# Ordering of the SP engine's skewed-ring copy DMAs against the PE's use of earlier blocks

A Trainium2 kernel in raw Bass, reviewed for correctness before it was run.

## The reference

~~~python
import numpy as np
import jax
import jax.numpy as jnp
def _softmax(x, axis=-1):
    return jax.nn.softmax(x, axis=axis)
def _gelu(x):
    return jax.nn.gelu(x, approximate=True)
def _silu(x):
    return jax.nn.silu(x)
def _sigmoid(x):
    return jax.nn.sigmoid(x)
def _layernorm(x, axis=-1, eps=1e-05):
    m = jnp.mean(x, axis=axis, keepdims=True)
    v = jnp.var(x, axis=axis, keepdims=True)
    return (x - m) / jnp.sqrt(v + eps)
def _scatter_add(tgt, idx, src, axis=0):
    return tgt.at[idx].add(src)
def _segment_sum(src, seg, n):
    return jax.ops.segment_sum(src, seg, n)
kernel_name = 'mk_gnn_resnorm_d4_gnn_r64_4beec7'
def setup_inputs(seed: int=0):
    np.random.seed(seed)
    _w = jnp.asarray
    def _rec_inputs():
        import jax
        import jax.numpy as jnp
        _gk = jax.random.key(seed)
        x = -0.000202 + 1 * jax.random.normal(jax.random.fold_in(_gk, 1), (100000, 64), jnp.float32)
        src = jax.random.randint(jax.random.fold_in(_gk, 2), (50000,), 0, 100000, jnp.int32)
        dst = jax.random.randint(jax.random.fold_in(_gk, 3), (50000,), 0, 100000, jnp.int32)
        _o = jnp.argsort(dst, stable=True)
        src = src[_o]
        dst = dst[_o]
        edge_attr_32 = 0.000216709 + 1.00012 * jax.random.normal(jax.random.fold_in(_gk, 12), (50000, 32), jnp.float32)
        return (x, src, dst, edge_attr_32)
    x, src, dst, edge_attr_32 = _rec_inputs()
    def _L0_gnn_setup():
        import jax, jax.numpy as jnp
        import numpy as np
        N_NODES = 100000
        N_EDGES = 25000
        def _mean_agg(h, src, dst, deg):
            summed = jax.ops.segment_sum(h[src], dst, num_segments=N_NODES)
            return summed / deg[:, None]
        def _sage_layer(h, src, dst, deg, w_self, w_neigh, b):
            h_neigh = _mean_agg(h, src, dst, deg)
            return jax.nn.relu(h @ w_self + h_neigh @ w_neigh + b)
        key = jax.random.key(seed)
        ks = jax.random.split(key, 10)
        feat = jax.random.normal(ks[0], (N_NODES, 64), dtype=jnp.float32)
        src = jax.random.randint(ks[1], (N_EDGES,), 0, N_NODES, dtype=jnp.int32)
        dst = jax.random.randint(ks[2], (N_EDGES,), 0, N_NODES, dtype=jnp.int32)
        def lin(k, din, dout):
            return jax.random.normal(k, (din, dout), dtype=jnp.float32) * (1.0 / np.sqrt(din))
        return {'feat': feat, 'src': src, 'dst': dst, 'ws0': lin(ks[3], 64, 128), 'wn0': lin(ks[4], 64, 128), 'b0': jnp.zeros((128,), jnp.float32), 'ws1': lin(ks[5], 128, 128), 'wn1': lin(ks[6], 128, 128), 'b1': jnp.zeros((128,), jnp.float32), 'ws2': lin(ks[7], 128, 64), 'wn2': lin(ks[8], 128, 64), 'b2': jnp.zeros((64,), jnp.float32)}
    _L0_gnn_all = _L0_gnn_setup()
    _L0_gnn_in = {k: v for k, v in _L0_gnn_all.items() if k in ('ws0', 'wn0', 'b0', 'ws1', 'wn1', 'b1', 'ws2', 'wn2', 'b2')}
    del _L0_gnn_all
    def _L1_gnn_setup():
        import jax, jax.numpy as jnp
        import numpy as np
        N_NODES = 100000
        def gcn_conv(x, W, b, src, dst, num_nodes):
            xw = x @ W
            loop = jnp.arange(num_nodes, dtype=src.dtype)
            s = jnp.concatenate([src, loop])
            d = jnp.concatenate([dst, loop])
            deg = jax.ops.segment_sum(jnp.ones_like(d, dtype=xw.dtype), d, num_segments=num_nodes)
            dis = jnp.where(deg > 0, jax.lax.rsqrt(deg), 0.0)
            norm = dis[s] * dis[d]
            msg = norm[:, None] * xw[s]
            out = jax.ops.segment_sum(msg, d, num_segments=num_nodes)
            return out + b
        key = jax.random.key(seed)
        k1, k2, k3, k4 = jax.random.split(key, 4)
        F, H, E = (64, 64, 1250000)
        x = jax.random.normal(k1, (N_NODES, F), dtype=jnp.float32)
        edge_index = jax.random.randint(k2, (2, E), 0, N_NODES, dtype=jnp.int64)
        W1 = jax.random.normal(k3, (F, H), dtype=jnp.float32) * (1.0 / np.sqrt(F))
        b1 = jnp.zeros((H,), dtype=jnp.float32)
        W2 = jax.random.normal(k4, (H, F), dtype=jnp.float32) * (1.0 / np.sqrt(H))
        b2 = jnp.zeros((F,), dtype=jnp.float32)
        return {'x': x, 'edge_index': edge_index, 'W1': W1, 'b1': b1, 'W2': W2, 'b2': b2}
    _L1_gnn_all = _L1_gnn_setup()
    _L1_gnn_in = {k: v for k, v in _L1_gnn_all.items() if k in ('W1', 'b1', 'W2', 'b2')}
    del _L1_gnn_all
    def _L2_gnn_setup():
        import jax, jax.numpy as jnp
        import numpy as np
        N_NODES = 100000
        N_EDGES = 25000
        DIM = 64
        key = jax.random.key(seed)
        k = jax.random.split(key, 6)
        x = jax.random.normal(k[0], (N_NODES, DIM), dtype=jnp.float32)
        edge_index = jax.random.randint(k[1], (2, N_EDGES), 0, N_NODES, dtype=jnp.int32)
        s = 1.0 / np.sqrt(DIM)
        W1 = jax.random.normal(k[2], (DIM, DIM), dtype=jnp.float32) * s
        b1 = jnp.zeros((DIM,), dtype=jnp.float32)
        W2 = jax.random.normal(k[3], (DIM, DIM), dtype=jnp.float32) * s
        b2 = jnp.zeros((DIM,), dtype=jnp.float32)
        return {'x': x, 'edge_index': edge_index, 'W1': W1, 'b1': b1, 'W2': W2, 'b2': b2}
    _L2_gnn_all = _L2_gnn_setup()
    _L2_gnn_in = {k: v for k, v in _L2_gnn_all.items() if k in ('W1', 'b1', 'W2', 'b2')}
    del _L2_gnn_all
    def _L3_gnn_setup():
        import jax, jax.numpy as jnp
        import numpy as np
        N_NODES = 50000
        N_EDGES = 12500
        D_NODE = 64
        D_EDGE = 32
        D_HID = 128
        def _mlp(x, W1, b1, W2, b2):
            return jax.nn.relu(x @ W1 + b1) @ W2 + b2
        key = jax.random.key(seed)
        ks = jax.random.split(key, 12)
        inp = {'nodes': jax.random.normal(ks[0], (N_NODES, D_NODE), dtype=jnp.float32), 'row': jax.random.randint(ks[1], (N_EDGES,), 0, N_NODES, dtype=jnp.int32), 'col': jax.random.randint(ks[2], (N_EDGES,), 0, N_NODES, dtype=jnp.int32), 'edge_features': jax.random.normal(ks[3], (N_EDGES, D_EDGE), dtype=jnp.float32)}
        d_in_msg = 2 * D_NODE + D_EDGE
        inp['mW1'] = jax.random.normal(ks[4], (d_in_msg, D_HID), dtype=jnp.float32) / np.sqrt(d_in_msg)
        inp['mb1'] = jnp.zeros((D_HID,), dtype=jnp.float32)
        inp['mW2'] = jax.random.normal(ks[5], (D_HID, D_NODE), dtype=jnp.float32) / np.sqrt(D_HID)
        inp['mb2'] = jnp.zeros((D_NODE,), dtype=jnp.float32)
        d_in_upd = 2 * D_NODE
        inp['uW1'] = jax.random.normal(ks[6], (d_in_upd, D_HID), dtype=jnp.float32) / np.sqrt(d_in_upd)
        inp['ub1'] = jnp.zeros((D_HID,), dtype=jnp.float32)
        inp['uW2'] = jax.random.normal(ks[7], (D_HID, D_NODE), dtype=jnp.float32) / np.sqrt(D_HID)
        inp['ub2'] = jnp.zeros((D_NODE,), dtype=jnp.float32)
        return inp
    _L3_gnn_all = _L3_gnn_setup()
    _L3_gnn_in = {k: v for k, v in _L3_gnn_all.items() if k in ('mW1', 'mb1', 'mW2', 'mb2', 'uW1', 'ub1', 'uW2', 'ub2')}
    del _L3_gnn_all
    return {'x': x, 'src': src, 'dst': dst, 'edge_attr_32': edge_attr_32, 'L0_gnn_ws0': _L0_gnn_in['ws0'], 'L0_gnn_wn0': _L0_gnn_in['wn0'], 'L0_gnn_b0': _L0_gnn_in['b0'], 'L0_gnn_ws1': _L0_gnn_in['ws1'], 'L0_gnn_wn1': _L0_gnn_in['wn1'], 'L0_gnn_b1': _L0_gnn_in['b1'], 'L0_gnn_ws2': _L0_gnn_in['ws2'], 'L0_gnn_wn2': _L0_gnn_in['wn2'], 'L0_gnn_b2': _L0_gnn_in['b2'], 'L1_gnn_W1': _L1_gnn_in['W1'], 'L1_gnn_b1': _L1_gnn_in['b1'], 'L1_gnn_W2': _L1_gnn_in['W2'], 'L1_gnn_b2': _L1_gnn_in['b2'], 'L2_gnn_W1': _L2_gnn_in['W1'], 'L2_gnn_b1': _L2_gnn_in['b1'], 'L2_gnn_W2': _L2_gnn_in['W2'], 'L2_gnn_b2': _L2_gnn_in['b2'], 'L3_gnn_mW1': _L3_gnn_in['mW1'], 'L3_gnn_mb1': _L3_gnn_in['mb1'], 'L3_gnn_mW2': _L3_gnn_in['mW2'], 'L3_gnn_mb2': _L3_gnn_in['mb2'], 'L3_gnn_uW1': _L3_gnn_in['uW1'], 'L3_gnn_ub1': _L3_gnn_in['ub1'], 'L3_gnn_uW2': _L3_gnn_in['uW2'], 'L3_gnn_ub2': _L3_gnn_in['ub2']}
def reference(x, src, dst, edge_attr_32, L0_gnn_ws0, L0_gnn_wn0, L0_gnn_b0, L0_gnn_ws1, L0_gnn_wn1, L0_gnn_b1, L0_gnn_ws2, L0_gnn_wn2, L0_gnn_b2, L1_gnn_W1, L1_gnn_b1, L1_gnn_W2, L1_gnn_b2, L2_gnn_W1, L2_gnn_b1, L2_gnn_W2, L2_gnn_b2, L3_gnn_mW1, L3_gnn_mb1, L3_gnn_mW2, L3_gnn_mb2, L3_gnn_uW1, L3_gnn_ub1, L3_gnn_uW2, L3_gnn_ub2):
    import jax
    import jax.numpy as jnp
    def _L0_gnn_ref(feat, src, dst, ws0, wn0, b0, ws1, wn1, b1, ws2, wn2, b2):
        import jax, jax.numpy as jnp
        import numpy as np
        N_NODES = 100000
        N_EDGES = 25000
        def _mean_agg(h, src, dst, deg):
            summed = jax.ops.segment_sum(h[src], dst, num_segments=N_NODES)
            return summed / deg[:, None]
        def _sage_layer(h, src, dst, deg, w_self, w_neigh, b):
            h_neigh = _mean_agg(h, src, dst, deg)
            return jax.nn.relu(h @ w_self + h_neigh @ w_neigh + b)
        deg_i = jax.ops.segment_sum(jnp.ones_like(dst, dtype=jnp.float32), dst, num_segments=N_NODES)
        deg = jnp.maximum(deg_i, 1.0)
        h = _sage_layer(feat, src, dst, deg, ws0, wn0, b0)
        h = _sage_layer(h, src, dst, deg, ws1, wn1, b1)
        h = _sage_layer(h, src, dst, deg, ws2, wn2, b2)
        return h
    def _L1_gnn_ref(x, edge_index, W1, b1, W2, b2):
        import jax, jax.numpy as jnp
        import numpy as np
        N_NODES = 100000
        def gcn_conv(x, W, b, src, dst, num_nodes):
            xw = x @ W
            loop = jnp.arange(num_nodes, dtype=src.dtype)
            s = jnp.concatenate([src, loop])
            d = jnp.concatenate([dst, loop])
            deg = jax.ops.segment_sum(jnp.ones_like(d, dtype=xw.dtype), d, num_segments=num_nodes)
            dis = jnp.where(deg > 0, jax.lax.rsqrt(deg), 0.0)
            norm = dis[s] * dis[d]
            msg = norm[:, None] * xw[s]
            out = jax.ops.segment_sum(msg, d, num_segments=num_nodes)
            return out + b
        src, dst = (edge_index[0], edge_index[1])
        h = gcn_conv(x, W1, b1, src, dst, N_NODES)
        h = jax.nn.relu(h)
        out = gcn_conv(h, W2, b2, src, dst, N_NODES)
        return out
    def _L2_gnn_ref(x, edge_index, W1, b1, W2, b2):
        import jax, jax.numpy as jnp
        import numpy as np
        N_NODES = 100000
        N_EDGES = 25000
        DIM = 64
        src, dst = (edge_index[0], edge_index[1])
        agg = jax.ops.segment_sum(x[src], dst, num_segments=N_NODES)
        h = x + agg
        h = jax.nn.relu(h @ W1 + b1) @ W2 + b2
        return x + jax.nn.relu(h)
    def _L3_gnn_ref(nodes, row, col, edge_features, mW1, mb1, mW2, mb2, uW1, ub1, uW2, ub2):
        import jax, jax.numpy as jnp
        import numpy as np
        N_NODES = 50000
        N_EDGES = 12500
        D_NODE = 64
        D_EDGE = 32
        D_HID = 128
        def _mlp(x, W1, b1, W2, b2):
            return jax.nn.relu(x @ W1 + b1) @ W2 + b2
        msg_in = jnp.concatenate([nodes[row], nodes[col], edge_features], axis=-1)
        messages = _mlp(msg_in, mW1, mb1, mW2, mb2)
        aggregated = jax.ops.segment_sum(messages, col, num_segments=nodes.shape[0])
        upd_in = jnp.concatenate([nodes, aggregated], axis=-1)
        return _mlp(upd_in, uW1, ub1, uW2, ub2)
    edge_index = jnp.stack([src, dst])
    x = _layernorm(x + _L0_gnn_ref(x, src, dst, L0_gnn_ws0, L0_gnn_wn0, L0_gnn_b0, L0_gnn_ws1, L0_gnn_wn1, L0_gnn_b1, L0_gnn_ws2, L0_gnn_wn2, L0_gnn_b2), axis=-1)
    x = _layernorm(x + _L1_gnn_ref(x, edge_index, L1_gnn_W1, L1_gnn_b1, L1_gnn_W2, L1_gnn_b2), axis=-1)
    x = _layernorm(x + _L2_gnn_ref(x, edge_index, L2_gnn_W1, L2_gnn_b1, L2_gnn_W2, L2_gnn_b2), axis=-1)
    x = _layernorm(x + _L3_gnn_ref(x, src, dst, edge_attr_32, L3_gnn_mW1, L3_gnn_mb1, L3_gnn_mW2, L3_gnn_mb2, L3_gnn_uW1, L3_gnn_ub1, L3_gnn_uW2, L3_gnn_ub2), axis=-1)
    return x
_drawn_inputs = setup_inputs
def setup_inputs(seed=0):
    import zlib
    import numpy as np
    out = dict(_drawn_inputs(seed))
    spreads = {'L0_gnn_b0': (0.0, 0.1),
     'L0_gnn_b1': (0.0, 0.1),
     'L0_gnn_b2': (0.0, 0.1),
     'L1_gnn_b1': (0.0, 0.1),
     'L1_gnn_b2': (0.0, 0.1),
     'L2_gnn_b1': (0.0, 0.432),
     'L2_gnn_b2': (0.0, 0.306),
     'L3_gnn_mb1': (0.0, 0.386),
     'L3_gnn_mb2': (0.0, 0.273),
     'L3_gnn_ub1': (0.0, 0.1),
     'L3_gnn_ub2': (0.0, 0.1)}
    factors = {}
    for name, (base, spread) in spreads.items():
        noise = np.random.default_rng([zlib.crc32(name.encode()), seed]).standard_normal(out[name].shape)
        drawn = base * np.exp(spread * noise) if base else spread * noise
        out[name] = jnp.asarray(drawn.astype(out[name].dtype))
    for name, factor in factors.items():
        out[name] = (out[name] * factor).astype(out[name].dtype)
    return out
~~~

## The kernel before

This version failed with a semaphore race:

~~~text
SemaphoreRace: SP (I-2265) increments semaphore 116:set0_16 from 145 to 161 and is not ordered after PE (I-5297)'s wait for it >= 145, which can be met by SP (I-2206) (incremented it to 17), SP (I-2207) (incremented it to 33), SP (I-2208) (incremented it to 49), SP (I-2209) (incremented it to 65), SP (I-2210) (incremented it to 81), SP (I-2211) (incremented it to 97), SP (I-2212) (incremented it to 113), SP (I-2213) (incremented it to 129), SP (I-2214) (incremented it to 145) and also by SP (I-2207) (incremented it to 33), SP (I-2208) (incremented it to 49), SP (I-2209) (incremented it to 65), SP (I-2210) (incremented it to 81), SP (I-2211) (incremented it to 97), SP (I-2212) (incremented it to 113), SP (I-2213) (incremented it to 129), SP (I-2214) (incremented it to 145) and this update: on hardware the wait may pass after either.
~~~

Parts that the change does not touch are left out, as marked.

~~~python
import concourse.bass as bass
from concourse import mybir
from contextlib import ExitStack
F32, BF16, I32, U8 = mybir.dt.float32, mybir.dt.bfloat16, mybir.dt.int32, mybir.dt.uint8
ALU = mybir.AluOpType
ACT = mybir.ActivationFunctionType
AX = mybir.AxisListType
P = 128
NT = 16
BN = P * NT
GT = 8
ET = 8
HT = 4
D = 64
H = 128
DE = 32
EPS = 1e-5
RB = 8
RING = RB * ET
IX = 4 * ET
SKEWS = 4
STEP = P // SKEWS
# ... lines 23 to 35 left out
def build(nc, z, a, out):
    ctx = ExitStack()
    NB = z.nb
    def sb(name, shape, dt=F32):
        return ctx.enter_context(nc.sbuf_tensor(name, shape, dt))
    def dram(name, shape, dt=F32):
        return nc.dram_tensor(name, shape, dt).ap()
    sets = [[ctx.enter_context(nc.semaphore(f"set{k}_{i}")) for i in range((78, 66)[k])] for k in range(2)]
    names, current = {}, [0]
    soft, base, first = {}, {}, [0]
    POOL_DMAS = ("wing0", "wing1", "rows0", "rows1", "pair0", "pair1", "g_rows", "g_old", "g_put")
    def kept(name):
        return f"{name}_{current[0]}" if name[0:2] == "g_" else name
    def S(name):
        if name in POOL_DMAS:
            key = kept(name)
            if key not in soft:
                soft[key] = ctx.enter_context(nc.semaphore(key))
# ... lines 54 to 111 left out
    ps_all = ctx.enter_context(nc.psum_tensor("ps_all", [P, 8 * 512], F32))
# ... lines 113 to 115 left out
    HOT = NT * P
    RING_D, RING_H = SKEWS * RING * (D + 1), RING * H
# ... lines 118 to 131 left out
    def setup():
        pro = ExitStack()
        def tb(name, shape, dt=F32):
            return pro.enter_context(nc.sbuf_tensor(name, shape, dt))
        E = z.etiles
# ... lines 137 to 148 left out
        CH = 8
# ... lines 150 to 167 left out
        NW = z.wide // P
        with nc.Block() as block:
            n_loads = [0]
            @block.sync
            def _(sp):
# ... lines 173 to 207 left out
                NR = z.tiles - NT
# ... lines 209 to 251 left out
            def _(ve):
# ... lines 253 to 257 left out
                V = nc.vector
# ... lines 259 to 299 left out
                C, INC, EXC, ENDS, A, B, CC, DD = range(8)
# ... lines 301 to 381 left out
    BIG = 1 << 22
    class General:
        def __init__(self, sums, width, table=None, direct=None):
            self.sums, self.width, self.table, self.direct = sums, width, table, direct
        def sync(self, sp):
            W = self.width
# ... lines 388 to 401 left out
        def gpsimd(self, pool):
            W = self.width
# ... lines 404 to 426 left out
        def vector(self, ve):
            W = self.width
            V = nc.vector
# ... lines 430 to 454 left out
        def tensor(self, pe):
            W = self.width
            if self.table is None and self.direct is None:
                pe.wait_ge(S("g_zero"), before(2))
            with pe.Fori(0, z.etiles) as k:
                pe.wait_ge(S("g_same"), now(k))
                pe.wait_ge(S("g_new"), before(k))
                if self.table is not None or self.direct is not None:
                    pe.wait_ge(S("g_rows" if self.direct is None else "g_direct"), landed("g_rows" if self.direct is None else "g_direct", k))
                pe.matmul(ps[0][:, 0:W], g_same[:, :], g_rows[:, 0:W], start=True, stop=True).then_inc(S("g_sum"), 1)
# ... lines 465 to 477 left out
    TURN = 4
# ... lines 479 to 485 left out
    def exists(m):
        return not isinstance(m, int) or m < NB
    def exists_before(m):
        return not isinstance(m, int) or m > 0
    def pre_of(q):
        return tmp[1][q][:, :]
# ... lines 492 to 497 left out
    LEAD = 3
    def gather_pool(pool, table, W, pitch, parts):
        def block(m, v, i, c):
            if v % 4 == 0:
                pool.wait_ge(S("ix"), landed("ix", c))
            if not isinstance(m, int) or m >= 2:
                pool.wait_ge(S(f"rows{v % 2}"), landed(f"rows{v % 2}", i - 1, ET))
            n = ET // len(parts)
            for k, summed in enumerate(parts):
                if not isinstance(m, int) or m >= LEAD:
                    pool.wait_ge(S(summed), before(m - (LEAD - 1)))
                gate(pool)
# ... lines 510 to 527 left out
    def one_hots(ve, m, q, at, pairs=False):
        V = nc.vector
# ... lines 530 to 547 left out
            skip_runtime_bounds_check_because="the table holds remainders by RING, and which of the skewed rings")[1]
            for k in ((0, 1) if pairs else (2,))]
    def sums(pe, tiles, out, W, at, places):
        first, n = tiles[0], len(places)
        def both(ap):
            return ap.rearrange("p (o w) -> p o w", o=1).to_broadcast([P, 2, W])
        for j in tiles:
            for k in range(n):
                rows = arena[:, bass.ds(places[k][j - first] * W, W)]
                wide = W == D and j % GT < GT - 1
                hot = hot_matrices(at, j // GT, True)[:, k, j % GT, :] if n == 2 else hot_matrices(at, j // GT)[:, j % GT, :]
                last = pe.matmul(out(j, 2) if wide else out(j, 1), hot,
                                 both(rows) if wide else rows, start=(k == 0), stop=(k == n - 1))
        return last
    def group(ap, q, W=D):
        return ap[:, q * GT * W:(q + 1) * GT * W]
    def tiles3(ap, W=D):
        return ap.rearrange("p (j w) -> p j w", w=W)
    def per_node(table, m, q):
        return table[:, bass.ds(m * NT + q * GT, GT)].unsqueeze(2).to_broadcast([P, GT, D])
    def row(b, W=D, n=GT):
        return b[:, :].unsqueeze(1).to_broadcast([P, n, W])
    def general_sums(u, W):
        return ring[:, u * NT * H:u * NT * H + NT * W]
    def norm_center(ve, m, pre, act_groups=()):
        V = nc.vector
        for q in range(2):
            ve.wait_ge(S(f"pre{q}"), now(m))
            V.tensor_reduce(stat[:, q, 0, :], tiles3(pre(q)), AX.X, ALU.add).then_inc(S(f"rs{q}"), 1)
        for q in range(2):
            ve.wait_ge(S(f"rs{q}"), now(m))
            if q in act_groups:
                ve.wait_ge(S(f"shift{q}"), before(m))
            V.tensor_scalar(stat[:, q, 1, :], stat[:, q, 0, :], -1.0 / D, None, ALU.mult).then_inc(S(f"nm{q}"), 1)
        for q in range(2):
            if q not in act_groups:
                ve.wait_ge(S(f"nm{q}"), now(m))
                V.tensor_tensor(tiles3(tmp[0][q][:, :]), tiles3(pre(q)),
                                stat[:, q, 1, :].unsqueeze(2).to_broadcast([P, GT, D]), ALU.add).then_inc(S(f"xc{q}"), 1)
    def norm_square(act, m, q, pre, by_act=False, adds=False):
        A = nc.scalar
        if by_act:
            act.wait_ge(S(f"nm{q}"), now(m))
            for j in range(GT):
                last = A.activation(store_a[1][:, (NT + q * GT + j) * D:(NT + q * GT + j + 1) * D], pre(q)[:, j * D:(j + 1) * D], ACT.Square,
                                    bias=stat[:, q, 1, j:j + 1], accum_out=stat[:, q, 2, j:j + 1])
            last.then_inc(S(f"vs{q}"), 1)
        elif adds:
            act.wait_ge(S(f"xc{q}"), now(m))
            act.wait_ge(S(f"sd{q}"), before(m))
            for j in range(GT):
                last = A.activation(sq[q][:, j * D:(j + 1) * D], tmp[0][q][:, j * D:(j + 1) * D], ACT.Square,
                                    accum_out=stat[:, q, 2, j:j + 1])
            last.then_inc(S(f"vs{q}"), 1)
        else:
            act.wait_ge(S(f"xc{q}"), now(m))
            act.wait_ge(S(f"vs{q}"), before(m))
            A.activation(sq[q][:, :], tmp[0][q][:, :], ACT.Square).then_inc(S(f"sq{q}"), 1)
    def norm_root(act, m):
        for q in range(2):
            act.wait_ge(S(f"vs{q}"), now(m))
            nc.scalar.activation(stat[:, q, 3, :], stat[:, q, 2, :], ACT.Sqrt, bias=eps_c[:, :], scale=1.0 / D).then_inc(S(f"sd{q}"), 1)
    def norm_apply(act, m, q, pre, to):
        act.wait_ge(S(f"shift{q}"), now(m))
        for j in range(GT):
            last = nc.scalar.activation(group(to, q)[:, j * D:(j + 1) * D], pre(q)[:, j * D:(j + 1) * D], ACT.Identity,
                                        bias=stat[:, q, 5, j:j + 1], scale=stat[:, q, 4, j:j + 1])
        last.then_inc(S(f"out{q}"), 1)
    def norm_var(ve, m, act_groups=()):
        for q in range(2):
            if q not in act_groups:
                ve.wait_ge(S(f"sq{q}"), now(m))
                nc.vector.tensor_reduce(stat[:, q, 2, :], tiles3(sq[q][:, :]), AX.X, ALU.add).then_inc(S(f"vs{q}"), 1)
    def norm_out(ve, m, to, act_groups=()):
        V = nc.vector
        for q in range(2):
            ve.wait_ge(S(f"sd{q}"), now(m))
            if q in act_groups:
                ve.wait_ge(S(f"out{q}"), before(m))
            V.reciprocal(stat[:, q, 4, :], stat[:, q, 3, :]).then_inc(S(f"rstd{q}"), 1)
        for q in range(2):
            ve.wait_ge(S(f"rstd{q}"), now(m))
            if q in act_groups:
                V.tensor_tensor(stat[:, q, 5, :], stat[:, q, 1, :], stat[:, q, 4, :], ALU.mult).then_inc(S(f"shift{q}"), 1)
            else:
                V.tensor_tensor(tiles3(group(to, q)), tiles3(tmp[0][q][:, :]),
                                stat[:, q, 4, :].unsqueeze(2).to_broadcast([P, GT, D]), ALU.mult).then_inc(S(f"out{q}"), 1)
    class Pass:
        ahead = 3
        double = True
        W = D
        pitch = D
        parts = ("agg0", "agg1")
        loads, stores, consumed = (), (), ()
        def __init__(self, number, table, general):
            self.number, self.table, self.gen = number, table, general
        def load_block(self, sp, m, u):
            for table, buf, W in self.loads:
                sp.dma_start(buf[u][:, 0:NT * W], block_of(table, m, W)).then_inc(S(f"in{u}"), 16)
        def load_sums(self, sp, m, u):
            sp.dma_start(general_sums(u, self.W), block_of(self.gen.sums, m, self.W)).then_inc(S(f"sums{u}"), 16)
        def load_index(self, sp, c):
            sp.dma_start(ix_now[:, bass.ds((c % 2) * IX, IX)], src_ix[:, bass.ds(c * IX, IX)]).then_inc(S("ix"), 16)
        def sync_rows_first(self, sp):
            self.load_index(sp, 0)
        def sync_rows_second(self, sp):
            sp.wait_ge(S("ix"), landed("ix", 0, self.lists))
            self.load_index(sp, 1)
        rows_signal, rows_dmas, lists = "rows", ET, 1
        def next_index(self, sp, m, i, v):
            if v % 4 == 2 and exists(m + 6):
                c = m // 4 if isinstance(m, int) else self.chunk
                for k in range(2):
                    name = f"{self.rows_signal}{k}"
                    sp.wait_ge(S(name), landed(name, i, self.rows_dmas))
                sp.wait_ge(S("ix"), landed("ix", c + 1, self.lists))
                self.load_index(sp, c + 2)
        def sync_rows(self, sp, m, i, u, v):
            self.next_index(sp, m, i, v)
        def sync_loop(self, sp, windows):
            if windows:
                self.sync_rows_first(sp)
            for u in range(2):
                self.load_block(sp, u, u)
                if not windows:
                    self.load_sums(sp, u, u)
            if windows and self.from_kept:
                self.load_kept_first(sp)
            if windows:
                self.sync_rows_second(sp)
            start_at_one(sp, self.other)
            def next_inputs(m, u):
                if exists(m + 2):
                    for name in self.consumed:
                        sp.wait_ge(S(name), now(m))
                    self.load_block(sp, m + 2, u)
                    if not windows:
                        self.load_sums(sp, m + 2, u)
            for m in range(self.inputs_ahead):
                next_inputs(m, m % 2)
            if windows:
                for m in range(2):
                    self.skewed(sp, m, m // 2, m % 2)
            if windows and self.from_kept:
                self.load_kept_last(sp)
            if windows:
                for m in range(2, self.skew_lead):
                    self.skewed(sp, m, m // 2, m % 2)
            def body(m, i, u, v):
                if windows:
                    to = (u + self.skew_lead) % 2
                    self.skewed(sp, m + self.skew_lead, i + (u + self.skew_lead - to) // 2, to)
                    self.sync_rows(sp, m, i, u, v)
                next_inputs(m + self.inputs_ahead, (u + self.inputs_ahead) % 2)
                if windows:
                    self.sync_hot_first(sp, m, i, u)
                for table, buf, W, signals in self.stores:
                    for name in signals:
                        sp.wait_ge(S(name), now(m))
                    sp.dma_start(block_of(table, m, W), buf[u][:, 0:NT * W]).then_inc(S(f"put{u}"), 16)
                if windows:
                    self.sync_hot(sp, m, i, u)
            n = (NB - 4) // 4
            with sp.Fori(0, n) as it:
                self.chunk = it
                for v in range(4):
                    body(it * 4 + v, it * 2 + v // 2, v % 2, v)
            for m in range(n * 4, NB):
                body(m, m // 2, m % 2, m)
            for u in range(2):
                sp.wait_ge(S(f"put{u}"), before(16 * len(self.stores) * (NB // 2)))
        inputs_ahead = 0
        def load_kept_last(self, sp):
            pass
        def sync_hot_first(self, sp, m, i, u):
            pass
        def sync_hot(self, sp, m, i, u):
            if self.from_kept:
                self.load_kept_next(sp, m, u)
        def inputs_in(self, eng, i, u):
            eng.wait_ge(S(f"in{u}"), landed(f"in{u}", i, len(self.loads)))
        def stored(self, eng, i, u):
            eng.wait_ge(S(f"put{u}"), before(i * 16 * len(self.stores)))
        def sums_here(self, ve, m, i, u, q, windows):
            if windows:
                ve.wait_ge(S(f"agg{q}"), now(m))
                return self.bank(u, q)[:, 0:GT * D]
            ve.wait_ge(S(f"sums{u}"), landed(f"sums{u}", i))
            return group(general_sums(u, D), q)
        two_windows = False
        skew_lead = 2
        SKEW_DMAS = 3 * (SKEWS - 1)
        def rows_in(self, pe, i, u):
            pe.wait_ge(S(f"skew{u}"), landed(f"skew{u}", i, self.SKEW_DMAS))
        def rows_landed(self, sp, m, i, u):
            sp.wait_ge(S(f"rows{u}"), landed(f"rows{u}", i, ET))
        def skewed(self, sp, m, i, u):
            if self.two_windows or not exists(m):
                return
            self.rows_landed(sp, m, i, u)
            W, at = self.pitch, (m % RB) * ET
            last = (at + (RING - 1)) % RING
            def ring_of(k, slot, n):
                return bass.ds((slot + k * RING) * W, n * W)
            for k in range(1, SKEWS):
                low = k * STEP
                for a, b, to, source, n in ((low, P, at, at, ET), (0, low, at, at + 1, ET - 1), (0, low, last, at, 1)):
                    sp.dma_start(arena[a:b, ring_of(k, to, n)], arena[a:b, ring_of(0, source, n)]).then_inc(S(f"skew{u}"), 16)
        def places(self, m, q):
            return places_of(m, range(q * GT, q * GT + GT)) if exists(m) else None
        def bank(self, u, q):
            return ps[q]
        def bank_free(self, pe, m, q):
            pe.wait_ge(S(f"mean{q}"), before(m))
        def collect(self, pe, m, i, u, q, places):
            if not exists(m):
                return
            if q == 0:
                self.rows_in(pe, i, u)
            pe.wait_ge(S(f"hot{q}"), now(m))
            self.bank_free(pe, m, q)
            sums(pe, range(q * GT, q * GT + GT), lambda j, n: self.bank(u, q)[:, (j % GT) * D:(j % GT + n) * D],
                 D, self.hot_at(u), places).then_inc(S(f"agg{q}"), 1)
        def hot_at(self, u):
            return RING_D + u * HOT if self.double else RING_H
        hot_used = ("agg0", "agg1")
        from_kept = False
        tensor_behind = 2
        def hot(self, ve, m, u, q, windows):
            if windows and exists(m) and not self.from_kept:
                back = 2 if self.double else 1
                if not isinstance(m, int) or m >= back:
                    ve.wait_ge(S(self.hot_used[q]), before(m + (1 - back)))
                one_hots(ve, m, q, self.hot_at(u), self.two_windows)
        def hots(self, ve, m, u, windows):
            for q in range(2):
                self.hot(ve, m, u, q, windows)
        def load_kept(self, sp, m, u):
            sp.dma_start(bytes8[u][:, :], kept_block(m)).then_inc(S(f"kept{u}"), 16)
        def load_kept_first(self, sp):
            for m in range(4):
                if m >= 2:
                    for q in range(2):
                        sp.wait_ge(S(f"hot{q}"), now(m - 2))
                self.load_kept(sp, m, m % 2)
        def load_kept_next(self, sp, m, u):
            if exists(m + 4):
                for q in range(2):
                    sp.wait_ge(S(f"hot{q}"), now(m + 2))
                self.load_kept(sp, m + 4, u)
        def widen_group(self, act, m, i, u, q, windows):
            if not windows or not exists(m):
                return
            act.wait_ge(S(f"kept{u}"), landed(f"kept{u}", i))
            if not isinstance(m, int) or m >= 2:
                act.wait_ge(S(self.hot_used[q]), before(m - 1))
            nc.scalar.activation(hot_matrices(self.hot_at(u), q), kept_matrices(u, q), ACT.Copy).then_inc(S(f"hot{q}"), 1)
        def widen(self, act, m, i, u, windows):
            for q in range(2):
                self.widen_group(act, m, i, u, q, windows)
        def widen_ahead(self, act, m, i, u, windows):
            self.widen(act, m + 3, i + 1 + u, 1 - u, windows)
        def hot_ahead(self, ve, m, u, q, windows):
            self.hot(ve, m + self.ahead, (u + self.ahead) % 2, q, windows)
        def hots_ahead(self, ve, m, u, windows):
            for q in range(2):
                self.hot_ahead(ve, m, u, q, windows)
        def take(self, ve, m, i, u, q, windows):
            pass
        def take_block(self, ve, m, i, u, windows):
            for q in range(2):
                self.take(ve, m, i, u, q, windows)
        def vector_loop(self, ve, windows):
            for m in range(self.ahead - 1):
                self.hots(ve, m, m, windows)
            self.take_block(ve, 0, 0, 0, windows)
            self.hots(ve, self.ahead - 1, (self.ahead - 1) % 2, windows)
            bodies(ve, lambda m, i, u: self.vector(ve, m, i, u, windows), by=TURN if windows else 2)
        def scalar_loop(self, act, windows):
            bodies(act, lambda m, i, u: self.scalar(act, m, i, u, windows), by=TURN if windows else 2,
                   behind=4 if self.from_kept else 2)
        def front(self, pe, m, i, u, windows):
            pass
        def tensor_loop(self, pe, windows):
            if windows:
                for q in range(2):
                    self.collect(pe, 0, 0, 0, q, self.places(0, q))
            self.front(pe, 0, 0, 0, windows)
            bodies(pe, lambda m, i, u: self.tensor(pe, m, i, u, windows), by=TURN if windows else 2, behind=self.tensor_behind)
        def gpsimd_windows(self, pool):
            gather_pool(pool, self.table, self.W, self.pitch, self.parts)
        def emit(self):
            self.other = next_pass(self.number)
            with nc.Block() as block:
                @block.sync
                def _(sp):
                    def general():
                        self.gen.sync(sp)
                        sp.wait_ge(S("g_all"), now(0))
                        self.sync_loop(sp, False)
                    both_ways(sp, general, lambda: self.sync_loop(sp, True))
                @block.gpsimd
                def _(pool):
                    both_ways(pool, lambda: self.gen.gpsimd(pool), lambda: self.gpsimd_windows(pool))
                @block.vector
                def _(ve):
                    def general():
                        self.gen.vector(ve)
                        self.vector_loop(ve, False)
                    both_ways(ve, general, lambda: self.vector_loop(ve, True))
                @block.scalar
                def _(act):
                    both_ways(act, lambda: self.scalar_loop(act, False), lambda: self.scalar_loop(act, True))
                @block.tensor
                def _(pe):
                    def general():
                        self.gen.tensor(pe)
                        self.tensor_loop(pe, False)
                    both_ways(pe, general, lambda: self.tensor_loop(pe, True))
            pass_over(self)
    def pair_transposes(pe, src, bank):
        for r in range(GT // 2):
            last = pe.transpose(bank[:, r * P:(r + 1) * P], src[:, r * P:(r + 1) * P], ident[:, :])
        return last
    def pair_products(pe, lhs, w, bank):
        for r in range(GT // 2):
            last = pe.matmul(bank[:, r * P:(r + 1) * P], lhs[:, r * P:(r + 1) * P], w[:, :], start=True, stop=True)
        return last
    class Sage2(Pass):
        loads = ((s2_t, load_a, D), (a["x_rows"], load_b, D))
        stores = ((x1_t, store_a, D, ("out0", "out1")), (y1_t, store_b, D, ("y0", "y1")))
        consumed = ("pre0", "pre1")
        def bank(self, u, q):
            return ps[q + 6 * u]
        def bank_free(self, pe, m, q):
            if not isinstance(m, int) or m >= 2:
                pe.wait_ge(S(f"mean{q}"), before(m - 1))
        inputs_ahead = 1
        tensor_behind = 4
        skew_lead = 4
        from_kept = True
        def load_kept_last(self, sp):
            self.load_kept_after(sp, 2, 4, 0)
        def load_kept_after(self, sp, back, m, u):
            for q in range(2):
                sp.wait_ge(S(f"hot{q}"), now(m - back))
            self.load_kept(sp, m, u)
        def sync_hot_first(self, sp, m, i, u):
            if exists(m + 5):
                self.load_kept_after(sp, 2, m + 5, 1 - u)
        def sync_hot(self, sp, m, i, u):
            pass
        def gather_in(self, ve, m, i, u, windows):
            V = nc.vector
            if not exists(m):
                return
            self.inputs_in(ve, i, u)
            for q in range(2):
                agg = self.sums_here(ve, m, i, u, q, windows)
                ve.wait_ge(S(f"xc{q}"), before(m))
                V.tensor_tensor(tiles3(tmp[1][q][:, :]), tiles3(agg), per_node(invdeg, m, q), ALU.mult).then_inc(S(f"mean{q}"), 1)
            for q in range(2):
                ve.wait_ge(S(f"mean{q}"), now(m))
                V.tensor_tensor(tmp[1][q][:, :], tmp[1][q][:, :], group(load_a[u], q), ALU.add).then_inc(S(f"sum{q}"), 1)
            for q in range(2):
                ve.wait_ge(S(f"sum{q}"), now(m))
                V.scalar_tensor_tensor(tmp[1][q][:, :], tmp[1][q][:, :], 0.0, group(load_b[u], q), ALU.max, ALU.add).then_inc(S(f"pre{q}"), 1)
        def center(self, ve, m):
            if not exists(m):
                return
            for q in range(2):
                ve.wait_ge(S(f"out{q}"), before(m))
            norm_center(ve, m, pre_of)
        def vector_loop(self, ve, windows):
            self.gather_in(ve, 0, 0, 0, windows)
            self.center(ve, 0)
            self.gather_in(ve, 1, 0, 1, windows)
            bodies(ve, lambda m, i, u: self.vector(ve, m, i, u, windows), by=TURN if windows else 2)
        def vector(self, ve, m, i, u, windows):
            V = nc.vector
            self.stored(ve, i, u)
            norm_out(ve, m, store_a[u])
            self.center(ve, m + 1)
            self.gather_in(ve, m + 2, i + 1, u, windows)
            for q in range(2):
                ve.wait_ge(S(f"mm{q}"), now(m))
                V.tensor_tensor(tiles3(group(store_b[u], q)), tiles3(ps[4 + q]), per_node(dis, m, q), ALU.mult).then_inc(S(f"y{q}"), 1)
        def scalar_loop(self, act, windows):
            for m in range(2):
                self.widen(act, m, 0, m, windows)
            for q in range(2):
                norm_square(act, 0, q, pre_of, adds=True)
            self.widen(act, 2, 1, 0, windows)
            self.widen_group(act, 3, 1, 1, 0, windows)
            super().scalar_loop(act, windows)
        def scalar(self, act, m, i, u, windows):
            norm_root(act, m)
            self.widen_group(act, m + 3, i + 1 + u, 1 - u, 1, windows)
            self.widen_group(act, m + 4, i + 2, u, 0, windows)
            for q in range(2):
                act.wait_ge(S(f"tr{q}"), now(m))
# ... lines 949 to 982 left out
    class Gcn1(Pass):
# ... lines 984 to 988 left out
        def bank_free(self, pe, m, q):
            if not isinstance(m, int) or m >= 2:
                pe.wait_ge(S(f"mean{q}"), before(m - 1))
        def take_block(self, ve, m, i, u, windows):
            V = nc.vector
# ... lines 994 to 1004 left out
        def vector(self, ve, m, i, u, windows):
            V = nc.vector
# ... lines 1007 to 1023 left out
        def front(self, pe, m, i, u, windows, places=None):
            if not exists(m):
                return
            if windows:
                self.collect(pe, *later(m, i, u), 0, places or self.places(m + 1, 0))
                places = self.places(m + 1, 1)
            for q in range(2):
# ... lines 1031 to 1042 left out
    class Gcn2(Pass):
# ... lines 1044 to 1049 left out
        def bank_free(self, pe, m, q):
            if not isinstance(m, int) or m >= 2:
                pe.wait_ge(S(f"mean{q}"), before(m - 1))
        def pre(self, u):
            return lambda q: (tmp[1], sq)[u][q][:, :]
        def take_block(self, ve, m, i, u, windows):
            V = nc.vector
# ... lines 1057 to 1100 left out
    class Gin(Pass):
# ... lines 1102 to 1112 left out
        def vector(self, ve, m, i, u, windows):
            V = nc.vector
# ... lines 1115 to 1182 left out
    CT = 4
# ... lines 1184 to 1191 left out
    class Chunks(Pass):
        parts = ("agg0", "agg1", "agg2", "agg3")
        hot_used = ("agg1", "agg3")
        def places(self, m, c):
            return places_of(m, range(c * CT, c * CT + CT), self.two_windows) if exists(m) else None
        def collect_chunk(self, pe, m, i, u, c, places):
# ... lines 1198 to 1204 left out
            W = self.pitch
# ... lines 1206 to 1216 left out
    class Sage0(Chunks):
# ... lines 1218 to 1222 left out
        def rows_landed(self, sp, m, i, u):
            if isinstance(m, int) and m == 0:
                sp.wait_ge(S("zeros"), before(3))
            super().rows_landed(sp, m, i, u)
        def load_block(self, sp, m, u):
            sp.dma_start(load_a[u][0:D, :], a["x_cols"][:, bass.ds(m * BN, BN)]).then_inc(S(f"in{u}"), 16)
        def take(self, ve, m, i, u, q, windows):
            if not exists(m):
                return
            V = nc.vector
# ... lines 1233 to 1257 left out
        def vector(self, ve, m, i, u, windows):
            V = nc.vector
# ... lines 1260 to 1271 left out
        def hot(self, ve, m, u, q, windows):
            if windows and (not isinstance(m, int) or 2 <= m < NB):
                ve.wait_ge(S(f"narrow{q}"), before(m - 1))
            super().hot(ve, m, u, q, windows)
# ... lines 1276 to 1288 left out
        def scalar(self, act, m, i, u, windows):
            A = nc.scalar
# ... lines 1291 to 1357 left out
    class Sage1(Chunks):
        W = H
# ... lines 1360 to 1395 left out
        def scalar(self, act, m, i, u, windows):
            A = nc.scalar
# ... lines 1398 to 1534 left out
    class Update(Pass):
# ... lines 1536 to 1538 left out
        MINE = GT * P
# ... lines 1540 to 1546 left out
        def wait_former(self, eng, signal, kind, c, m, windows):
            s = c % 2
            if kind == "m":
                eng.wait_ge(S(f"m{signal}{s}"), before(m + 2))
                if not isinstance(m, int) or m > 0:
                    eng.wait_ge(S(f"u{signal}{s}"), before(m * 2))
            elif c >= 2:
# ... lines 1554 to 1575 left out
        def gpsimd_windows(self, pool):
            def block(m, v, i, c):
                u = v % 2
                if v % 4 == 0:
                    pool.wait_ge(S("ix"), landed("ix", c, 2))
                if not isinstance(m, int) or m >= 2:
                    pool.wait_ge(S(f"pair{u}"), landed(f"pair{u}", i - 1, 2 * ET))
                    for h in range(2):
# ... lines 1584 to 1628 left out
        def vector(self, ve, m, i, u, windows):
            V = nc.vector
# ... lines 1631 to 1766 left out
    def roots(number):
        other = next_pass(number)
        T = z.tiles
        above, root, quot = store_a[0][:, 0:T], store_a[1][:, 0:T], store_b[0][:, 0:T]
        with nc.Block() as block:
# ... lines 1772 to 1779 left out
            def _(ve):
                V = nc.vector
# ... lines 1782 to 1837 left out
OUT_ROWS = (100000, D)
WEIGHTS = ["L0_gnn_ws0", "L0_gnn_wn0", "L0_gnn_b0", "L0_gnn_ws1", "L0_gnn_wn1", "L0_gnn_b1", "L0_gnn_ws2", "L0_gnn_wn2",
           "L0_gnn_b2", "L1_gnn_W1", "L1_gnn_b1", "L1_gnn_W2", "L1_gnn_b2", "L2_gnn_W1", "L2_gnn_b1", "L2_gnn_W2", "L2_gnn_b2",
           "L3_gnn_mW1", "L3_gnn_mb1", "L3_gnn_mW2", "L3_gnn_mb2", "L3_gnn_uW1", "L3_gnn_ub1", "L3_gnn_uW2", "L3_gnn_ub2"]
def kernel(**inputs):
# ... lines 1843 to 1847 left out
    E = z.etiles * P
# ... lines 1849 to 1867 left out
    a = {n: nc.dram_tensor(n, v.shape, mybir.dt.from_np(v.dtype), kind="ExternalInput").ap() for n, v in arrays.items()}
    out = nc.dram_tensor("out", [z.rows, D], F32, kind="ExternalOutput").ap()
# ... lines 1870 to 1874 left out
~~~

## The change

The SP engine copies each gathered block of rows into three rotated copies of the ring and signals them on one of two semaphores, `skew0` or `skew1`. The change makes SP hold the copies of block m until the PE has signalled `agg0` for block m-2. The PE raises that signal only after it has waited for block m-2's copies, so a semaphore is incremented again only once its earlier count has been used. The rest of the pipeline stays as it was.

~~~diff
--- before.py
+++ after.py
@@ -744,8 +744,10 @@
         def skewed(self, sp, m, i, u):
             if self.two_windows or not exists(m):
                 return
             self.rows_landed(sp, m, i, u)
+            if not isinstance(m, int) or m >= 2:
+                sp.wait_ge(S("agg0"), before(m - 1))
             W, at = self.pitch, (m % RB) * ET
             last = (at + (RING - 1)) % RING
             def ring_of(k, slot, n):
                 return bass.ds((slot + k * RING) * W, n * W)
~~~

## The check

The check is the build for the chip, then a run in the instruction-level simulator with its race detector on. The run must end, and the outputs must be finite and agree with the reference within bounds. The ways it can end:

A. it passes
B. a data race: two accesses to the same memory (SBUF, PSUM or DRAM) that nothing orders, a PSUM bank conflict among them
C. a semaphore race: a wait that different increments can meet, or an increment or clear that is not ordered with a wait and can change what the wait sees
D. deadlock or hang: instructions wait on each other for ever, whether the build finds the cycle, the simulator stops, or the run times out
E. NaN or inf turns up in an output or on the way
F. wrong values: finite, but they differ from the reference by more than the check allows
G. a read of memory that was never written or still holds another tile's data, or an access out of bounds
H. the build refuses the kernel: no space, an operand or instruction that the hardware rules do not allow, or a check of the builder such as low-precision accumulation
I. the chip stops the program with an error

## The review, before the run

**The reported race.** `SKEW_DMAS = 3 * (SKEWS - 1)` is 9, and semaphores start at 1. Block 0 therefore takes `skew0` to 1 + 9·16 = 145, and the PE waits for exactly that.

Without the new wait, block 2's first increment could stand in for a late one of block 0. The Trainium skill's "DMA: Bandwidth & Descriptors" describes this: completions of two DMAs in flight on one semaphore can fill each other's count.

The new `sp.wait_ge(S("agg0"), before(m - 1))` needs m-1 increments, so `agg0` has been raised for blocks 0..m-2. For m = 2 that is one increment, value 2. In `collect`, `rows_in` precedes the matmuls that raise `agg0`, so SP's increment now follows the PE's wait. The parity is right because m and m-2 share `u`. The reported race is closed wherever `rows_in` guards `agg0`; `collect_chunk` is not shown but presumably does the same.

**Other semaphores, read as safe.**
- `rows{u}`: Pool waits `landed(..., i - 1, ET)` before its next increments, so no partial count is ambiguous.
- `ix`: SP itself waits before each later load.
- `kept{u}`: each reload waits for `hot`, which ACT raises after its own `kept` wait.
- `in{u}` and `put{u}`: reloads follow `consumed`, and stores follow the signals named in `stores`.
- `agg0`: only the PE increments it, in order.

**New wait in the steady loop.** With `skew_lead` 2, body m waits for `agg0` of block m. Block m's copies went out in body m-2 and its inputs no later than that. For Sage2 with lead 4, body m waits for block m+2. That needs `mean0` of block m, `hot0` of m+2 (kept bytes loaded at body m-3) and copies issued at body m-2. No cycle appears.

**Ring reuse.** Eight blocks of eight slots are kept. In `gather_pool` the gather runs ahead of `agg` by at most `LEAD` blocks. Slot `last` of each rotated copy is filled by the next block, so correctness there depends on the places table, which is not shown. This is a residual data-race risk.

**Prologue of `sync_loop`, the least trusted place.** The order is `for m in range(self.inputs_ahead): next_inputs(m, m % 2)`, then `for m in range(2): self.skewed(...)`. With the default `inputs_ahead = 0` nothing happens first. Sage2 sets `inputs_ahead = 1` and `consumed = ("pre0", "pre1")`.

1. `next_inputs(0, 0)` passes `exists(2)`, since 100000 nodes make about 49 blocks of 2048. SP waits for `pre0 >= now(0)`, one real increment.
2. `pre0` comes only from `gather_in`. For block 0 on the windows path that waits in `sums_here`: `ve.wait_ge(S(f"agg{q}"), now(m))`.
3. `agg0` for block 0 comes from `collect`, whose `rows_in` waits for `skew0 >= 145`.
4. Those nine DMAs are issued by `skewed(sp, 0, 0, 0)`, which stands after `next_inputs` in SP's own program.

SP waits for the vector engine, the vector engine for the PE, and the PE for SP. The visible part of Sage2 overrides neither `rows_in`, `skewed` nor `sync_loop`, and `two_windows` stays False, so `skewed` does not return early. `load_kept_last` correctly stands after the first two skews; the early input reload does not. The change leaves this order alone.

The old run most likely stopped in the first aggregation pass: SP I-2206 is too early for a third pass when SP and PE of one pass lie about 3000 instructions apart. It therefore says nothing about Sage2. With the first pass repaired, the run should reach Sage2 and stop there.

**Numerics, shapes, build.** The change adds only a wait; no operand, shape or dtype changes.

Chances: A 9%, B 8%, C 6%, D 69%, E 1%, F 3%, G 2%, H 1%, I 1%.

Forecast: D

## The result

The version deadlocked.

~~~text
DeadlockException: Deadlock detected!
simulate(): machine quiescent with 5 timeline(s) still parked — deadlock:
  core 0 I-13030: parked on SemWait { wait: SyncWait { sync_type: semaphore, id: 187, ant_name: Some("set1_9"), wait_mode: sem_ge_imm, wait_value: Some(2), wait_reg: None }, receive_overhead_ns: 0 }
  core 0 I-13936: parked on SemWait { wait: SyncWait { sync_type: semaphore, id: 202, ant_name: Some("set1_24"), wait_mode: sem_ge_imm, wait_value: Some(2), wait_reg: None }, receive_overhead_ns: 8 }
  core 0 I-14762: parked on SemWait { wait: SyncWait { sync_type: semaphore, id: 202, ant_name: Some("set1_24"), wait_mode: sem_ge_imm, wait_value: Some(2), wait_reg: None }, receive_overhead_ns: 11 }
  core 0 I-15362: parked on SemWait { wait: SyncWait { sync_type: semaphore, id: 211, ant_name: Some("set1_33"), wait_mode: sem_ge_imm, wait_value: Some(2), wait_reg: None }, receive_overhead_ns: 4 }
  core 0 I-15965: parked on SemWait { wait: SyncWait { sync_type: semaphore, id: 200, ant_name: Some("set1_22"), wait_mode: sem_ge_imm, wait_value: Some(145), wait_reg: None }, receive_overhead_ns: 12 }
  Core 0: SP waits for PE, PE waits for SP.
  The program has branches, so an instruction said to be still to come may never run.
  Core 0: SP is stuck at I-13030 (EventSemaphore, just before kernel.py:646): set1_9 (Sem187) is 1 and must be >= 2. PE I-31136 (Matmult, kernel.py:1188) would add 1, but comes 1807 instructions after I-15965, where PE is stuck; 25 more instructions would add to it.
  Core 0: PE is stuck at I-15965 (EventSemaphore, just before kernel.py:559): set1_22 (Sem200) is 1 and must be >= 145. SP I-13034 (DMACopy, kernel.py:757) would add 16, but comes 3 instructions after I-13030, where SP is stuck; 51 more instructions would add to it.
  Core 0: ACT is stuck at I-15362 (EventSemaphore, just before kernel.py:599): set1_33 (Sem211) is 1 and must be >= 2. SP I-17982 (ISA, kernel.py:68) would add 1, but comes 335 instructions after I-13030, where SP is stuck; 21 more instructions would add to it.
  Core 0: PL is stuck at I-13936 (EventSemaphore, just before kernel.py:512): set1_24 (Sem202) is 1 and must be >= 2. PE I-16021 (Matmult, kernel.py:559) would add 1, but comes 16 instructions after I-15965, where PE is stuck; 16 more instructions would add to it.
  Core 0: DVE is stuck at I-14762 (EventSemaphore, just before kernel.py:910): set1_24 (Sem202) is 1 and must be >= 2. PE I-16021 (Matmult, kernel.py:559) would add 1, but comes 16 instructions after I-15965, where PE is stuck; 16 more instructions would add to it.
~~~

## The repair

A later version passed the same check. Against the failing version:

~~~diff
--- before.py
+++ after.py
@@ -677,23 +677,23 @@
                 self.sync_rows_second(sp)
             start_at_one(sp, self.other)
             def next_inputs(m, u):
                 if exists(m + 2):
                     for name in self.consumed:
                         sp.wait_ge(S(name), now(m))
                     self.load_block(sp, m + 2, u)
                     if not windows:
                         self.load_sums(sp, m + 2, u)
+            if windows:
+                for m in range(2):
+                    self.skewed(sp, m, m // 2, m % 2)
             for m in range(self.inputs_ahead):
                 next_inputs(m, m % 2)
-            if windows:
-                for m in range(2):
-                    self.skewed(sp, m, m // 2, m % 2)
             if windows and self.from_kept:
                 self.load_kept_last(sp)
             if windows:
                 for m in range(2, self.skew_lead):
                     self.skewed(sp, m, m // 2, m % 2)
             def body(m, i, u, v):
                 if windows:
                     to = (u + self.skew_lead) % 2
                     self.skewed(sp, m + self.skew_lead, i + (u + self.skew_lead - to) // 2, to)
@@ -739,20 +739,22 @@
         SKEW_DMAS = 3 * (SKEWS - 1)
         def rows_in(self, pe, i, u):
             pe.wait_ge(S(f"skew{u}"), landed(f"skew{u}", i, self.SKEW_DMAS))
         def rows_landed(self, sp, m, i, u):
             sp.wait_ge(S(f"rows{u}"), landed(f"rows{u}", i, ET))
         def skewed(self, sp, m, i, u):
             if self.two_windows or not exists(m):
                 return
             self.rows_landed(sp, m, i, u)
+            sp.sem_inc(S("copying"), 1)
             if not isinstance(m, int) or m >= 2:
                 sp.wait_ge(S("agg0"), before(m - 1))
+            sp.sem_inc(S("copying"), 1)
             W, at = self.pitch, (m % RB) * ET
             last = (at + (RING - 1)) % RING
             def ring_of(k, slot, n):
                 return bass.ds((slot + k * RING) * W, n * W)
             for k in range(1, SKEWS):
                 low = k * STEP
                 for a, b, to, source, n in ((low, P, at, at, ET), (0, low, at, at + 1, ET - 1), (0, low, last, at, 1)):
                     sp.dma_start(arena[a:b, ring_of(k, to, n)], arena[a:b, ring_of(0, source, n)]).then_inc(S(f"skew{u}"), 16)
         def places(self, m, q):
~~~

## Which parts matter

Each of these was run through the same check:

- only the part of the repair at lines 686 to 687 (from `for m in range(self.inputs_ahead):`) of the failing version: deadlocked, as before
- only the part of the repair at lines 691 to 691 (from `if windows and self.from_kept:`) of the failing version: deadlocked, as before
- only the part of the repair at lines 748 to 750 (from `if not isinstance(m, int) or m >= 2:`) of the failing version: deadlocked, as before
- the repair without its part at lines 686 to 687 (from `for m in range(self.inputs_ahead):`) of the failing version: deadlocked, as before
- the repair without its part at lines 691 to 691 (from `if windows and self.from_kept:`) of the failing version: deadlocked, as before
- the repair without its part at lines 748 to 750 (from `if not isinstance(m, int) or m >= 2:`) of the failing version: passed the check

## Why

**The lines.** In `sync_loop` the failing version has this order:

`for m in range(self.inputs_ahead):`
`next_inputs(m, m % 2)`

and, after it, the loop `for m in range(2):` that calls `self.skewed(sp, m, m // 2, m % 2)`. `Pass` has `inputs_ahead = 0`, so the first loop is empty. `Sage2` has `inputs_ahead = 1` and `consumed = ("pre0", "pre1")`, so SP first executes `next_inputs(0, 0)`.

**The cycle, each engine in code order.**

1. SP: the waits for `pre0` and `pre1`, then `load_block` for block 2, then the copies of block 0. SP is parked just before kernel.py:646. Counted from the hunk headers, that is the DMA in `load_block`. `set1_9` is 1 and must be 2, one real increment.
2. DVE: the wait for `agg`, then the `mean` multiply, then the `sum` add, then the operation that raises `pre{q}`. DVE is parked just before kernel.py:910, the `mean` multiply in `Sage2.gather_in`, with `set1_24` at 1 and needing 2.
3. PE: `rows_in`, then the matmuls that raise `agg0`. PE is parked just before kernel.py:559, the matmul in `sums`. It needs `set1_22` at 145 = 1 + 9 · 16, block 0's nine copies.
4. Those copies are kernel.py:757, in `skewed`, and the tool places the next one 3 instructions after SP's stuck wait.

So SP waits for DVE, DVE for PE, and PE for SP. The headline names only SP and PE. For `set1_9` the tool offers a PE matmul at kernel.py:1188, whereas `gather_in` raises `pre{q}` on DVE. That fits semaphore numbers being reused by other passes, an inference.

ACT, just before kernel.py:599, needs a count from block 0's centring. Pool, just before kernel.py:512, needs `agg0`. Both are only downstream.

**The change under review.** Its wait is skipped for m below 2, and SP never reached `skewed` in this pass, so it takes no part in the cycle. The same order stood in the earlier version, which stopped on a race in `set0`. That the earlier version would deadlock with that race ignored is not run.

**The repair.** The copies of blocks 0 and 1 now come before `next_inputs(0, 0)`. PE can then collect block 0, DVE can raise `pre0` and `pre1`, and SP goes on. This cures the cycle: no wait is weakened.

The runs of parts agree. The ranges 686–687 and 691 fit the same move read as taking the two `inputs_ahead` lines out and putting them back before line 691. Put back only, the first call still blocks. Taken out only, block 2 is never loaded. SP then gets no further than body 0, whose second store waits for block 0's `y0`: DVE raises that after `gather_in` for block 2, which needs `in0` at 65 while it stands at 33. Their messages are not shown, so this is from the code.

The two `sem_inc(S("copying"), 1)` lines are irrelevant here: without them the check passed. What they are for is not settled, nor whether moving block 0's copies alone would do.

## On a chip

Yes: the three engines wait on each other's semaphores by program order alone, so the chip would hang too. This rests on the code and on the Trainium skill's "Debugging Trainium Hangs", which lists unsatisfiable semaphore waits as a cause of hangs; no chip run is shown.

## The review in hindsight

The review was right in letter and cause. The deciding step was reading the prologue of `sync_loop` with the subclass's value `inputs_ahead = 1` instead of the default 0. It then followed `pre0` back through `gather_in`, `sums_here` and `rows_in` to copies that "stands after `next_inputs` in SP's own program". The tool's stuck lines 646, 910 and 559, and the copies it names at 757, are those four places.

It also saw that the added wait was not a party, and that an early stop in another pass could have hidden the order. The race in `set0` and the deadlock in `set1` are consistent with that. Its argument from instruction numbers for which pass the earlier run stopped in was looser than the rest, but the forecast did not hang on it. Its check of the reported race also held: the passing version keeps that wait.

## What to carry to other kernels

When a fix lets a program get past its first reported fault, reread the passes that the earlier run had not reached, with each subclass's own settings put into the shared code. In a software pipeline's prologue, list what each engine issues before each of its waits, and check that the wait does not need, directly or through other engines, something issued later on the same engine. When such a call is moved, move it whole: here each half of the move alone still deadlocked.
